# A change to a kernel

A Trainium2 kernel in raw Bass. Each change is traced through the code before it is run; then its result is given, and at the end why.

## The inputs

From the reference program:

~~~python
kernel_name = 'mk_decoder_postln_d1_seqx_r4_14c534'
~~~

The reference program's inputs, by name, type and shape:

~~~text
x: float32 [4, 512, 256]
ctx_1024: float32 [4, 512, 256]
L0_attn_Wq: float32 [256, 128]
L0_attn_Wk: float32 [256, 128]
L0_attn_Wg1: float32 [256, 16]
L0_attn_Wg2: float32 [16, 128]
L0_attn_Wv: float32 [256, 256]
L0_attn_Wg: float32 [256, 256]
L0_attn_bg: float32 [256]
L0_attn_Wo: float32 [256, 256]
L0_xattn_W_q: float32 [256, 256]
L0_xattn_W_k: float32 [256, 256]
L0_xattn_W_v: float32 [256, 256]
L0_xattn_W_o: float32 [256, 256]
L0_xattn_b_o: float32 [256]
L0_ffn_W_r: float32 [256, 256]
L0_ffn_W_k: float32 [256, 256]
L0_ffn_W_v: float32 [256, 256]
L0_ffn_mu_r: float32 [256]
L0_ffn_mu_k: float32 [256]
~~~

## The kernel

This version passes the check below. Parts that the changes do not touch are left out, as marked.

~~~python
from contextlib import ExitStack
import concourse.bass as bass
from concourse import mybir
ALU = mybir.AluOpType
ACT = mybir.ActivationFunctionType
F32 = mybir.dt.float32
BF16 = mybir.dt.bfloat16
AX = mybir.AxisListType
P = 128
B, S, D = 4, 512, 256
H = 16
DK, DV = 8, 16
HD = 16
ND = D // P
NT = S // P
NG = H // 4
EPS = 1e-5
LAG = 6
SLOTS_K = [0, 0, 1, 1, 0, 2]
SLOTS_Q = [0, 1, 0, 1, 2, 0]
VQ = 8
VE = DV // VQ
RQ = DV // 4
NS = 16 * len(SLOTS_K)
NR = NS + 3
LAST = B - 1
STEPS = range(-2, B + 2)
def stages(s):
    return [x if 0 <= x < B else None for x in (s + 2, s + 1, s, s - 1, s - 2)]
SIDE_USES = {
# ... lines 31 to 38 left out
def gate_slot(r):
    return 10 if r >= 2 else 9
def decay_slot(s):
    return (6, 3) if s < 0 else (7, 0)
def scan_quarter(s, e):
    return 27 + 3 * e // 2 if s == -1 else 29 + 34 * e // 15
SCANS = {s: {scan_quarter(s, e): e for e in range(DV)} for s in STEPS}
SUM_QUARTERS = {s: {(35, 41, 47, 54)[q] if s == -1 else (40, 48, 57, 66)[q]: q for q in range(RQ)} for s in STEPS}
def value_feature(k):
    return 8 * (k // 8) + 2 * (k % 4) + k % 8 // 4
def scan_bank(s, name):
    return 7 if s < 0 else 0
MAXIMA = {}
# ... lines 52 to 59 left out
PARTS = {(2, 1): ("b", 1), (5, 1): ("b", 2), (10, 1): ("b", 3), (14, 2): ("o", 0)}
ROWS = {(2, 3): ("b", 1), (5, 3): ("b", 2), (10, 3): ("b", 3), (15, 0): ("o", 0)}
TAIL = [("ty0", 0), ("ty1", 2), ("ty2", 3), ("ty3", 4), ("tt0", 1), ("tt1", 5), ("tr0", 6), ("tf0", 0),
        ("tr1", 2), ("tf1", 3), ("tw0", 4), ("tw1", 1)]
FIRST_SUMS = {(14, 2): 0, (14, 3): 1, (15, 0): 2, (15, 2): 3}
def number_uses():
    uses, signals, at = {}, {}, {}
    def use(name, batch, bank):
        if batch is None:
            return
        uses[bank] = uses.get(bank, 0) + 1
        if name not in ("o0", "o1"):
            signals[bank] = signals.get(bank, 0) + 1
        at[name, batch] = (bank, uses[bank], signals.get(bank, 0))
    use("wkg", 0, 2)
    for s in STEPS:
        stage = dict(zip("robfe", stages(s)))
        r = stage["r"]
        for n in range(H):
            for i in range(NT):
                q = SUM_QUARTERS[s].get(NT * n + i)
                if q in (0, 2):
                    use(f"o{q // 2}", stage["r"], scan_bank(s, "o"))
                if r is not None and n == gate_slot(r) and i % 2 == 1:
                    use(f"gz{i // 2}", r, 1)
                if r is not None and (n, i) == decay_slot(s):
                    use("decay", r, 5 if s < 0 else 2)
                if (n, i) in SIDE_USES:
# ... lines 88 to 95 left out
                use(f"s{n}.{i}", stage["b"], 5 + i % 2)
                if n % 4 == 1 and i == 0:
                    use(f"pv{n // 4}", stage["b"], 7)
    for name, bank in TAIL:
        use(name, LAST, bank)
    return at
USES = number_uses()
BANK = {name: use[0] for (name, _), use in USES.items()}
FIRST = 1
def count(per, b, n):
    return b * per + (n + FIRST)
def build(nc, t):
    ctx = ExitStack()
    with ctx:
        def sb(name, shape, dt=F32):
            return ctx.enter_context(nc.sbuf_tensor(name, shape, dt))
        counting = []
        def sem(name):
            counting.append(ctx.enter_context(nc.semaphore(name)))
            return counting[-1]
        banks = [ctx.enter_context(nc.psum_tensor(f"bank{i}", [P, 512], F32)) for i in range(8)]
        full = [sem(f"bank{i}_full") for i in range(8)]
        free = [sem(f"bank{i}_free") for i in range(8)]
        wq = sb("wq", [P, ND, P])
        wk = sb("wk", [P, ND, P])
        wg1T = sb("wg1T", [16, D])
        wkg = sb("wkg", [P, ND, P])
        hsum = sb("hsum", [P, ND * H])
        wg2 = sb("wg2", [16, P])
        wv = sb("wv", [P, ND, D])
        wg = sb("wg", [P, ND, D])
        bg = sb("bg", [P, ND])
        wo = sb("wo", [P, ND, D])
        xwq = sb("xwq", [P, ND, D])
        xwk = sb("xwk", [P, ND, D])
        xwv = sb("xwv", [P, ND, D])
        xwo = sb("xwo", [P, NG, D])
        xbo = sb("xbo", [P, D])
        fwr = sb("fwr", [P, ND, D])
        fwk = sb("fwk", [P, ND, D])
        fwv = sb("fwv", [P, ND, D])
        mur = sb("mur", [P, ND])
        muk = sb("muk", [P, ND])
        hsel = sb("hsel", [P, 2, 32])
        mavg = sb("mavg", [P, P])
        ident = sb("ident", [P, P])
        identb = sb("identb", [P, P], BF16)
# ... lines 143 to 151 left out
        W = sb("W", [P, DV, S])
# ... lines 153 to 156 left out
        x1b = sb("x1b", [P, 2, NT, D])
        x1T = sb("x1T", [P, ND, S])
        full32 = sb("full32", [P, ND, S])
        parts = sb("parts", [P, 3, ND, S], BF16)
        cT = sb("cT", [P, ND, S])
        KS = sb("KS", [NR, H, S], BF16)
        QS = sb("QS", [NR, H, S], BF16)
        Vs = sb("Vs", [P, NT, H, 32])
        MX = sb("MX", [P, H * NT])
        MR = sb("MR", [P, 2, 16])
        MP = sb("MP", [P, 8, 16], BF16)
        mrow = sb("mrow", [48, P], BF16)
        PT = sb("PT", [P, 2, NT, S])
        den = sb("den", [P, S])
        OT = sb("OT", [P, NG, S])
        x2 = sb("x2", [P, NT, D])
        x2T = sb("x2T", [P, ND, S + 1])
        xr = sb("xr", [P, ND, S])
        xk = sb("xk", [P, ND, S])
        ka = sb("ka", [P, ND, S])
        rl = sb("rl", [P, NT, D])
        sq = xk
        ra = xr[:, :, :].rearrange("p a (t n) -> p (a t) n", n=D)
        y3 = rl
        za = x1T[:, :, :].rearrange("p a (t n) -> p (a t) n", n=D)
        st = [sb(f"st{n}", [P, NT, 6]) for n in range(3)]
        mv = [sb(f"mv{n}", [P, NT, 2]) for n in range(3)]
        rs = [sb(f"rs{n}", [P, NT]) for n in range(3)]
        w_in = ctx.enter_context(nc.semaphore("w_in"))
        w2_in = ctx.enter_context(nc.semaphore("w2_in"))
        cst = ctx.enter_context(nc.semaphore("cst"))
        ks_set = ctx.enter_context(nc.semaphore("ks_set"))
        xT_in = sem("xT_in"); xt_in = sem("xt_in"); cT_in = sem("cT_in")
        v_32 = sem("v_32"); v_out = sem("v_out"); u_dve = sem("u_dve"); u_pool = sem("u_pool")
        v_in = [sem(f"v_in{q}") for q in range(VQ)]
        v_sum = ctx.enter_context(nc.semaphore("v_sum")); kz_abs = sem("kz_abs"); kz_exp = sem("kz_exp"); kz_ln = sem("kz_ln")
        kz_ls = sem("kz_ls");
        z_abs = sem("z_abs"); z_exp = sem("z_exp"); z_ln = sem("z_ln"); z_ls = sem("z_ls"); z_sig = sem("z_sig")
        gate_z = sem("gate_z")
        s_done = sem("s_done"); p_done = sem("p_done"); r_done = sem("r_done")
        o_sq = sem("o_sq"); o_rs = sem("o_rs"); o_gate = sem("o_gate"); gated = sem("gated")
        st_done = [sem(f"st{n}_done") for n in range(3)]
        mv_done = [sem(f"mv{n}_done") for n in range(3)]
        ve_done = [sem(f"ve{n}_done") for n in range(3)]
        rs_done = [sem(f"rs{n}_done") for n in range(3)]
        x1_done = sem("x1_done"); x1b_done = sem("x1b_done")
        K_hi = sem("K_hi"); K_r1 = sem("K_r1"); K_mid = sem("K_mid"); K_lo = sem("K_lo"); K_out = sem("K_out")
        Q_hi = sem("Q_hi"); Q_r1 = sem("Q_r1"); Q_mid = sem("Q_mid"); Q_lo = sem("Q_lo"); Q_out = sem("Q_out")
        K_in = [sem(f"K_in{g}") for g in range(NG)]
        Q_in = [sem(f"Q_in{g}") for g in range(NG)]
        m_step = sem("m_step"); m_parts = sem("m_parts"); m_in = sem("m_in")
        pv_done = sem("pv_done"); d_sh = sem("d_sh"); d_ln = sem("d_ln"); d_inv = sem("d_inv"); normal = sem("normal")
        x2_done = sem("x2_done"); mix_p = sem("mix_p"); mix_done = sem("mix_done")
        r_abs = sem("r_abs"); r_exp = sem("r_exp"); r_ln = sem("r_ln"); r_ls = sem("r_ls"); r_sig = sem("r_sig")
        ka2 = sem("ka2"); f_mul = sem("f_mul"); x3_done = sem("x3_done"); o_out = sem("o_out")
        l_ln = sem("l_ln"); l_rs = sem("l_rs")
        loads = [(wv, "wv"), (wg1T, "wg1T"), (wg2, "wg2"), (wq, "wq"), (wk, "wk"), (wg, "wg"),
                 (bg, "bg"), (ident, "ident"), (mur, "mur"), (muk, "muk"), (hsel, "hsel"), (mavg, "mavg")]
        loads2 = [(xwk, "xwk"), (wo, "wo"), (xwq, "xwq"), (xwv, "xwv"), (xwo, "xwo"),
                  (fwr, "fwr"), (fwk, "fwk"), (fwv, "fwv")]
        W_ALL = 16 * len(loads)
        W2_ALL = 16 * (len(loads2) + 1)
        CST = 9
        out_v = t["out"].rearrange("b (t p) d -> b p t d", p=P)
        xtok_v = t["x"].rearrange("b (t p) d -> b p t d", p=P)
        def full_of(name, b):
            bank, _, signal = USES.get((name, b), (0, 0, 0))
            return full[bank], signal + FIRST
        def free_for(name, b):
            bank, use, _ = USES[name, b]
            return free[bank], use - 1 + FIRST
        def read(name, b):
            bank, use, _ = USES[name, b]
            return free[bank], use + FIRST
        def bank_of(name, b):
            return BANK[name] if b is None else USES[name, b][0]
        def filled(name, b=None):
            return full[bank_of(name, b)]
        def emptied(name, b=None):
            return free[bank_of(name, b)]
        def bank(name, b=None):
            return banks[bank_of(name, b)]
        def tokens(name):
            return bank(name)[:, :].rearrange("p (t n) -> p t n", t=2)
        def product_of(r, e):
            if r == 0:
                return u_dve, e + 1 + FIRST
            made = DV // 2 * (r - 1) + e // 2 + 1
            return (u_dve, DV + made + FIRST) if e % 2 else (u_pool, made + FIRST)
        def values_in(queue, r, q):
            heads = t["v_rows"][r].rearrange("t (h q e) n -> q (t h) (e n)", q=VQ, e=VE)
            queue.dma_start(W[:, VE * q:VE * q + VE, :], heads[q].unsqueeze(1).broadcast_to([H, DK, VE * S])).then_inc(v_in[q], 16)
        def halves(name):
            return bank(name)[:, :].rearrange("p (m n) -> p m n", m=2)
        block = ctx.enter_context(nc.Block())
        @block.sync
        def _(sp):
# ... lines 254 to 258 left out
            sp.dma_start(cT[:, :, :], t["cT"][0]).then_inc(cT_in, 16)
            for dst, name in loads2:
                sp.dma_start(dst[tuple(slice(None) for _ in dst.shape)], t[name]).then_inc(w2_in, 16)
            sp.dma_start(xbo[:, :], t["xbo"][None, :].broadcast_to([P, D])).then_inc(w2_in, 16)
            sp.dma_start(xtok[:, :, :], xtok_v[0]).then_inc(xt_in, 16)
            def keys_in(b, g):
                sp.wait_ge(ks_set, 3)
                sp.wait_ge(K_out, count(48, b, 48))
                sp.wait_ge(*full_of(f"s{4 * g + 3}.2", b - 1))
                sp.wait_ge(*full_of(f"s{4 * g + 3}.3", b - 1))
                for s, part in enumerate(SLOTS_K):
                    heads = t["k_parts"][b, part, g // 2].rearrange("(h d) n -> d h n", d=HD)
                    sp.dma_start(KS[HD * s:HD * s + HD, 4 * g:4 * g + 4, :],
                                 heads[:, 4 * (g % 2):4 * (g % 2) + 4, :]).then_inc(K_in[g], 16)
            def queries_in(b, g):
                sp.wait_ge(Q_out, count(48, b, 48))
                sp.wait_ge(*full_of(f"s{4 * g + 3}.2", b - 1))
                sp.wait_ge(*full_of(f"s{4 * g + 3}.3", b - 1))
                for s, part in enumerate(SLOTS_Q):
                    heads = t["q_parts"][b, part, g // 2].rearrange("(h d) n -> d h n", d=HD)
                    sp.dma_start(QS[HD * s:HD * s + HD, 4 * g:4 * g + 4, :],
                                 heads[:, 4 * (g % 2):4 * (g % 2) + 4, :]).then_inc(Q_in[g], 16)
            for s in STEPS:
                r, o, b, f, e = stages(s)
                if b is not None:
                    keys_in(b, NG - 1)
                    queries_in(b, NG - 1)
                if o is not None and b is not None:
                    sp.wait_ge(*full_of("V1", b))
                    sp.dma_start(cT[:, :, :], t["cT"][o]).then_inc(cT_in, 16)
                if e is not None and e < LAST:
                    sp.wait_ge(x3_done, count(NT, e, NT))
                    sp.dma_start(out_v[e], y3[:, :, :]).then_inc(o_out, 16)
                if o is not None:
                    for p, part in enumerate((K_hi, K_mid, K_lo)):
                        sp.wait_ge(part, count(1, o, 1))
                        sp.dma_start(t["k_parts"][o, p].rearrange("t p n -> p t n"), parts[:, p, :, :]).then_inc(K_out, 16)
                    keys_in(o, 0)
                if r is not None:
                    sp.wait_ge(v_32, count(ND, r, ND))
# ... lines 299 to 307 left out
                if o is not None:
                    keys_in(o, 1)
                    for p, part in enumerate((Q_hi, Q_mid, Q_lo)):
                        sp.wait_ge(part, count(1, o, 1))
                        sp.dma_start(t["q_parts"][o, p].rearrange("t p n -> p t n"), parts[:, p, :, :]).then_inc(Q_out, 16)
                    queries_in(o, 0)
                    queries_in(o, 1)
                if r is not None and r + 1 < B:
                    sp.wait_ge(*full_of("gz1", r))
                    sp.dma_start(xT[:, :, :], t["xT"][r + 1]).then_inc(xT_in, 16)
                if o is not None:
                    keys_in(o, 2)
                    queries_in(o, 2)
            for h in range(2):
                sp.wait_ge(x3_done, count(NT, LAST, 2 * h + 2))
                sp.dma_start(out_v[LAST][:, 2 * h:2 * h + 2, :], y3[:, 2 * h:2 * h + 2, :]).then_inc(o_out, 16)
            sp.wait_ge(o_out, 16 * (B + 1) + FIRST)
            sp.wait_ge(v_out, 16 * B + FIRST)
            sp.wait_ge(K_out, 48 * B + FIRST)
            sp.wait_ge(Q_out, 48 * B + FIRST)
        @block.tensor
        def _(pe):
            pe.wait_ge(w_in, W_ALL)
            pe.wait_ge(cst, CST)
            def project(out, w_of, x_of):
                for k in range(ND):
                    ins = pe.matmul(out, w_of(k), x_of(k), start=(k == 0), stop=(k == ND - 1))
                return ins
            def by_feature(name, b, w, m, x):
                pe.wait_ge(*free_for(name, b))
                project(bank(name)[:, :], lambda k: w[:, k, m * P:(m + 1) * P], lambda k: x[:, k, :]).then_inc(filled(name), 1)
            def by_token(name, b, x, w, m, tiles=ND):
                pe.wait_ge(*free_for(name, b))
                for half in range(2):
                    tt = 2 * m + half
                    for k in range(tiles):
                        ins = pe.matmul(bank(name)[:, half * D:(half + 1) * D], x[:, k, tt * P:(tt + 1) * P],
                                        w[:, k, :], start=(k == 0), stop=(k == tiles - 1))
                ins.then_inc(filled(name), 1)
            def turn(name, b, x, m):
                pe.wait_ge(*free_for(name, b))
                for tt in range(NT):
                    ins = pe.transpose(bank(name)[:, tt * P:(tt + 1) * P], x[:, tt, m * P:(m + 1) * P], ident[:, :])
                ins.then_inc(filled(name), 1)
            def reduce_four(a, q):
                g, i = q // 2, q % 2
                pe.wait_ge(p_done, count(DV, a, 4 * q + 4))
                if i == 0:
                    pe.wait_ge(*free_for(f"o{g}", a))
                for j in range(4):
                    ins = pe.matmul(bank(f"o{g}", a)[32 * j:32 * j + 32, :], hsel[:, i, :], W[:, 4 * q + j, :],
                                    start=(i == 0), stop=(i == 1))
                ins.then_inc(r_done, 1)
            def max_rows(b, g):
                pe.wait_ge(m_parts, count(NG, b, g + 1))
                pe.wait_ge(*free_for(f"mr{g}", b))
                pe.transpose(bank(f"mr{g}")[:, 0:P // 2].bitcast(BF16),
                             MP[:, :, :].rearrange("p s n -> p (s n)"), identb[:, :]).then_inc(filled(f"mr{g}"), 1)
            def max_tile(b, h, i):
                if h % 4 == 0 and i == 0:
                    pe.wait_ge(K_in[h // 4], count(96, b, 96))
                    pe.wait_ge(Q_in[h // 4], count(96, b, 96))
                n = f"m{h}.{i}"
                pe.wait_ge(*free_for(n, b))
                pe.matmul(bank(n)[:, :], QS[0:NS, h, i * P:(i + 1) * P], KS[0:NS, h, :],
                          start=True, stop=True).then_inc(filled(n), 1)
            def score_tile(b, n, j):
                g, kt, h = n // 4, n % 4, 4 * (n // 4) + j
                if j == 0 and kt == 0:
                    pe.wait_ge(m_in, count(16 * NG, b, 16 * (g + 1)))
                name = f"s{n}.{j}"
                pe.wait_ge(*free_for(name, b))
                pe.matmul(bank(name)[:, :], KS[0:NR, h, kt * P:(kt + 1) * P], QS[0:NR, h, :],
                          start=True, stop=True).then_inc(filled(name), 1)
            def value_row(b, n):
# ... lines 383 to 390 left out
                for j in range(4):
                    ins = pe.matmul(bank(f"pv{g}")[32 * j:32 * j + 32, :], Vs[:, kt, 4 * g + j, :], PT[:, n % 2, j, :],
                                    start=(kt == 0), stop=(kt == NT - 1))
                ins.then_inc(pv_done, 1)
            def projecting(r, at, sums):
                if at == (3, 2):
# ... lines 397 to 412 left out
            def gated_end(o, at, sums):
# ... lines 414 to 419 left out
                if at == (1, 2):
                    pe.wait_ge(w2_in, W2_ALL)
                    pe.wait_ge(cT_in, count(16, o, 16))
                    by_feature("K0", o, xwk, 0, cT)
                if at == (1, 3):
                    by_feature("K1", o, xwk, 1, cT)
                if at == (4, 0):
                    pe.wait_ge(gated, count(1, o, 1))
                    by_token("gy0", o, oS, wo, 0)
                if at == (4, 1):
                    by_token("gy1", o, oS, wo, 1)
                if at == (6, 1):
                    pe.wait_ge(x1_done, count(NT, o, NT))
                    turn("gt0", o, x1b[:, o % 2, :, :], 0)
                if at == (6, 2):
                    turn("gt1", o, x1b[:, o % 2, :, :], 1)
                if at == (7, 0):
                    pe.wait_ge(*read("gt0", o))
                    pe.wait_ge(*read("gt1", o))
                    by_feature("Q0", o, xwq, 0, x1T)
                if at == (7, 1):
                    by_feature("Q1", o, xwq, 1, x1T)
            def feed_forward(f, at):
                if at == (2, 2):
                    pe.wait_ge(normal, count(NG, f, NG))
                    by_token("y0", f, OT, xwo, 0, NG)
                if at == (3, 0):
                    by_token("y1", f, OT, xwo, 1, NG)
                if at == (5, 3):
                    pe.wait_ge(x2_done, count(NT, f, NT))
                    turn("t0", f, x2, 0)
                if at == (6, 0):
                    turn("t1", f, x2, 1)
                if at == (8, 0):
                    pe.wait_ge(mix_done, count(2, f, 1))
                    by_token("r0", f, xr, fwr, 0)
                if at == (8, 2):
                    by_token("r1", f, xr, fwr, 1)
                if at == (9, 0):
                    pe.wait_ge(mix_done, count(2, f, 2))
                    by_feature("f0", f, fwk, 0, xk)
                if at == (9, 3):
                    by_feature("f1", f, fwk, 1, xk)
                if at == (11, 3):
                    pe.wait_ge(ka2, count(2, f, 2))
                    by_token("w0", f, ka, fwv, 0)
                if at == (12, 3):
                    by_token("w1", f, ka, fwv, 1)
            pe.wait_ge(*free_for("wkg", 0))
            for k in range(ND):
                ins = pe.matmul(bank("wkg", 0)[:, k * P:(k + 1) * P], wg1T[:, k * P:(k + 1) * P], wg2[:, :],
                                start=True, stop=True)
            ins.then_inc(filled("wkg", 0), 1)
            def first_sums(tile):
                name = f"ty{tile}"
                pe.wait_ge(*free_for(name, LAST))
                pe.wait_ge(normal, count(NG, LAST, NG - 1))
                for k in range(NG - 1):
                    pe.matmul(bank(name)[:, 0:D], OT[:, k, tile * P:(tile + 1) * P], xwo[:, k, :],
                              start=(k == 0), stop=False)
            def keep_busy(name, b, times):
                pe.wait_ge(*free_for(name, b))
                for _ in range(times):
                    pe.matmul(bank(name)[:, :].rearrange("p (a n) -> p a n", a=NT), identb[:, :],
                              identb[:, :].unsqueeze(1).broadcast_to([P, NT, P]), start=True, stop=True)
            def tail():
                def turn_half(h):
                    keep_busy(f"tt{h}", LAST, (5, 8)[h])
                    pe.wait_ge(x2_done, count(NT, LAST, 2 * h + 2))
                    for m in range(ND):
                        for tt in range(2):
                            at = m * D + tt * P
                            ins = pe.transpose(bank(f"tt{h}")[:, at:at + P], x2[:, 2 * h + tt, m * P:(m + 1) * P], ident[:, :])
                    ins.then_inc(filled(f"tt{h}"), 1)
                def mixed_half(h):
                    pe.wait_ge(mix_done, count(2, LAST, 2 * h + 1))
                    by_token(f"tr{h}", LAST, xr, fwr, h)
                    pe.wait_ge(mix_done, count(2, LAST, 2 * h + 2))
                    pe.wait_ge(*free_for(f"tf{h}", LAST))
                    for m in range(ND):
                        for k in range(ND):
                            ins = pe.matmul(halves(f"tf{h}")[:, m, :], fwk[:, k, m * P:(m + 1) * P],
                                            xk[:, k, h * D:(h + 1) * D], start=(k == 0), stop=(k == ND - 1))
                    ins.then_inc(filled(f"tf{h}"), 1)
                def out_half(h):
                    pe.wait_ge(ka2, count(2, LAST, h + 1))
                    by_token(f"tw{h}", LAST, ka, fwv, h)
                keep_busy("tt0", LAST, 16)
                pe.wait_ge(normal, count(NG, LAST, NG))
                for tile in range(NT):
                    name = f"ty{tile}"
                    pe.matmul(bank(name)[:, 0:D], OT[:, NG - 1, tile * P:(tile + 1) * P], xwo[:, NG - 1, :],
                              start=False, stop=True).then_inc(filled(name), 1)
                turn_half(0)
# ... lines 514 to 546 left out
        def _(act):
# ... lines 548 to 617 left out
            def gated_end(o, at):
# ... lines 619 to 639 left out
                    act.wait_ge(*read("K1", o))
                    act.wait_ge(Q_out, count(48, o, 0))
                    act.activation(parts[:, 0, :, :], full32[:, :, :], ACT.Copy).then_inc(K_hi, 1)
                if at == (3, 0):
                    act.wait_ge(K_r1, count(1, o, 1))
                    act.activation(parts[:, 1, :, :], full32[:, :, :], ACT.Copy).then_inc(K_mid, 1)
                if at in ((6, 2), (6, 3)):
                    m = at[1] - 2
                    act.wait_ge(*full_of(f"gt{m}", o))
                    act.wait_ge(*full_of("Q1", o - 1))
                    act.activation(x1T[:, m, :], bank(f"gt{m}")[:, :], ACT.Copy).then_inc(emptied(f"gt{m}"), 1)
                if at in ((7, 1), (7, 2)):
                    m = at[1] - 1
                    act.wait_ge(*full_of(f"Q{m}", o))
                    act.wait_ge(K_lo, count(1, o, 1))
                    act.wait_ge(v_out, count(16, min(o + 1, B - 1), 16))
                    act.activation(full32[:, m, :], bank(f"Q{m}")[:, :], ACT.Copy,
                                   scale=float(HD) ** -0.5).then_inc(emptied(f"Q{m}"), 1)
                if at == (7, 2):
                    act.wait_ge(*read("Q0", o))
                    act.wait_ge(*read("Q1", o))
                    act.wait_ge(K_out, count(48, o, 48))
                    act.activation(parts[:, 0, :, :], full32[:, :, :], ACT.Copy).then_inc(Q_hi, 1)
# ... lines 663 to 665 left out
            def feed_forward(f, at):
                if at in ((6, 0), (6, 1)):
                    m = at[1]
                    act.wait_ge(*full_of(f"t{m}", f))
                    act.wait_ge(mix_done, count(2, f, 0))
                    act.activation(x2T[:, m, 1:S + 1], bank(f"t{m}")[:, :], ACT.Copy).then_inc(emptied(f"t{m}"), 1)
                if at in ((8, 1), (8, 3)):
                    m = at[1] // 2
                    act.wait_ge(*full_of(f"r{m}", f))
                    act.wait_ge(o_out, count(16, f, 0))
                    act.activation(rl[:, 2 * m:2 * m + 2, :], tokens(f"r{m}"), ACT.Copy).then_inc(emptied(f"r{m}"), 1)
                if at == (9, 0):
                    act.wait_ge(*read("r1", f))
                    act.wait_ge(x3_done, count(NT, f, 0))
                    act.activation(ra[:, :, :], rl[:, :, :], ACT.Abs).then_inc(r_abs, 1)
                if at == (9, 3):
                    act.wait_ge(r_abs, count(1, f, 1))
                    act.activation(ra[:, :, :], ra[:, :, :], ACT.Exp, scale=-1.0).then_inc(r_exp, 1)
                if at == (10, 2):
                    act.wait_ge(r_exp, count(1, f, 1))
                    act.activation(ra[:, :, :], ra[:, :, :], ACT.Ln, bias=one[:, :]).then_inc(r_ln, 1)
                if at in ((9, 1), (10, 1)):
                    m = at[0] - 9
                    act.wait_ge(*full_of(f"f{m}", f))
                    act.wait_ge(*full_of("w1", f - 1))
                    act.activation(ka[:, m, :], bank(f"f{m}")[:, :], ACT.Relu).then_inc(emptied(f"f{m}"), 1)
                    act.wait_ge(*read(f"f{m}", f))
                    act.activation(ka[:, m, :], ka[:, m, :], ACT.Square).then_inc(ka2, 1)
                if at == (11, 1):
                    act.wait_ge(r_ls, count(1, f, 1))
                    act.activation(ra[:, :, :], ra[:, :, :], ACT.Exp).then_inc(r_sig, 1)
            def max_rows(b, g):
                act.wait_ge(*full_of(f"mr{g}", b))
                act.wait_ge(m_in, count(16 * NG, b, 16 * g))
                act.activation(mrow[:, :], bank(f"mr{g}")[0:48, 0:P // 2].bitcast(BF16), ACT.Copy).then_inc(emptied(f"mr{g}"), 1)
                act.wait_ge(*read(f"mr{g}", b))
                act.dma_start(QS[NS:NR, 4 * g:4 * g + 4, :], mrow[:, :]).then_inc(m_in, 16)
            def exp_tile(b, n, j):
                name = f"s{n}.{j}"
                act.wait_ge(*full_of(name, b))
                if j == 0:
                    act.wait_ge(pv_done, FIRST + max(H * b + n - 1, 0))
                act.activation(PT[:, n % 2, j, :], bank(name)[:, :], ACT.Exp).then_inc(emptied(name), 1)
            def unload(b, g):
                act.wait_ge(pv_done, count(H, b, 4 * (g + 1)))
                act.wait_ge(*full_of("y1", b - 1))
                act.activation(OT[:, g, :], bank(f"pv{g}")[:, :], ACT.Copy).then_inc(emptied(f"pv{g}"), 1)
            def invert(b, g):
                act.wait_ge(d_sh, count(NG, b, g + 1))
                act.activation(den[:, :], den[:, :], ACT.Ln).then_inc(d_ln, 1)
                act.wait_ge(d_ln, count(NG, b, g + 1))
                act.activation(den[:, :], den[:, :], ACT.Exp, scale=-1.0).then_inc(d_inv, 1)
            def tail():
                def inverse_deviation_half(n, h, k):
                    act.wait_ge(mv_done[n], count(1, LAST, h + 1))
                    act.activation(rs[n][:, 2 * h:2 * h + 2], mv[n][:, 2 * h:2 * h + 2, 1], ACT.Ln,
                                   bias=eps[:, :]).then_inc(l_ln, 1)
                    act.wait_ge(l_ln, FIRST + k)
                    act.activation(rs[n][:, 2 * h:2 * h + 2], rs[n][:, 2 * h:2 * h + 2], ACT.Exp, scale=-0.5).then_inc(l_rs, 1)
                def turned(h):
                    act.wait_ge(*full_of(f"tt{h}", LAST))
                    act.wait_ge(mix_done, count(2, LAST, 0))
                    act.activation(x2T[:, :, 1 + h * D:1 + (h + 1) * D], halves(f"tt{h}"), ACT.Copy).then_inc(emptied(f"tt{h}"), 1)
                def squared(h):
                    act.wait_ge(*full_of(f"tf{h}", LAST))
                    act.wait_ge(*full_of("w1", LAST - 1))
                    act.activation(ka[:, :, h * D:(h + 1) * D], halves(f"tf{h}"), ACT.Relu).then_inc(emptied(f"tf{h}"), 1)
                    act.wait_ge(*read(f"tf{h}", LAST))
                    act.activation(ka[:, :, h * D:(h + 1) * D], ka[:, :, h * D:(h + 1) * D], ACT.Square).then_inc(ka2, 1)
                def soft_half(h):
                    z = za[:, 2 * h:2 * h + 2, :]
                    act.wait_ge(*full_of(f"tr{h}", LAST))
                    act.wait_ge(*full_of("Q1", LAST))
                    act.activation(z, halves(f"tr{h}"), ACT.Abs).then_inc(r_abs, 1)
                    act.wait_ge(r_abs, count(1, LAST, h + 1))
                    act.activation(z, z, ACT.Exp, scale=-1.0).then_inc(r_exp, 1)
                    act.wait_ge(r_exp, count(1, LAST, h + 1))
                    act.activation(z, z, ACT.Ln, bias=one[:, :]).then_inc(r_ln, 1)
                def sigmoid_half(h):
                    z = za[:, 2 * h:2 * h + 2, :]
                    act.wait_ge(r_ls, count(1, LAST, h + 1))
                    act.activation(z, z, ACT.Exp).then_inc(r_sig, 1)
# ... lines 748 to 759 left out
            for s in STEPS:
                r, o, b, f, e = stages(s)
                stage = {"r": r, "o": o, "b": b, "f": f, "e": e}
                for n in range(H):
                    group = ((f, NG - 1) if n == 1 else (b, n // 4 - 1)) if n % 4 == 1 else (None, None)
                    for i in range(NT):
                        if i == 0 and group[0] is not None:
                            unload(*group)
                        if r is not None:
                            projecting(r, (n, i), s)
                        if f is not None and f < LAST:
                            feed_forward(f, (n, i))
                        if o is not None:
                            gated_end(o, (n, i))
                        if b is not None:
                            exp_tile(b, n, i)
                        if (n, i) in ROWS and stage[ROWS[n, i][0]] is not None:
                            max_rows(stage[ROWS[n, i][0]], ROWS[n, i][1])
                        if i == 2 and group[0] is not None:
                            invert(*group)
                        if n == 0 and i == 3 and b is not None:
                            for m in range(2):
                                act.wait_ge(*full_of(f"V{m}", b))
                                act.wait_ge(pv_done, count(H, b, 0))
                                act.activation(Vs[:, 2 * m:2 * m + 2, :, 0:HD],
                                               bank(f"V{m}")[:, :].rearrange("p (t h e) -> p t h e", t=2, e=HD),
# ... lines 786 to 788 left out
        def _(dve):
# ... lines 790 to 800 left out
            dve.scalar_tensor_tensor(by_head, hsum[:, :].unsqueeze(2).broadcast_to([P, ND * H, DV]), -1.0 / DV, by_head,
                                     ALU.mult, ALU.add).then_inc(cst, 1)
            dve.memset(Vs[:, :, :, HD:HD + 1], 1.0).then_inc(ks_set, 1)
            dve.memset(Vs[:, :, :, HD + 1:32], 0.0).then_inc(ks_set, 1)
            dve.memset(KS[NS:NR, :, :], -1.0).then_inc(ks_set, 1)
            dve.wait_ge(cst, CST)
            def first_rest(hi, r1, b):
                dve.wait_ge(hi, count(1, b, 1))
                dve.tensor_tensor(full32[:, :, :], full32[:, :, :], parts[:, 0, :, :], ALU.subtract).then_inc(r1, 1)
            def second_rest(mid, lo, b):
                dve.wait_ge(mid, count(1, b, 1))
                dve.tensor_tensor(parts[:, 2, :, :], full32[:, :, :], parts[:, 1, :, :], ALU.subtract).then_inc(lo, 1)
            def statistics(n, src, b, half):
                for tt in (2 * half, 2 * half + 1):
                    ins = dve.bn_stats(st[n][:, tt, :], src[:, tt, :])
                ins.then_inc(st_done[n], 1)
                if half == 0:
                    return
                dve.wait_ge(st_done[n], count(2, b, 2))
                for tt in range(NT):
                    ins = dve.bn_aggr(mv[n][:, tt, :], st[n][:, tt, :])
                ins.then_inc(mv_done[n], 1)
            def norm(n, src, dst, done, b):
                dve.wait_ge(rs_done[n], count(1, b, 1))
                for tt in range(NT):
                    dve.tensor_scalar(dst[:, tt, :], src[:, tt, :], mv[n][:, tt, 0:1], rs[n][:, tt:tt + 1],
                                      ALU.subtract, ALU.mult).then_inc(done, 1)
# ... lines 828 to 872 left out
            def feed_forward(f, at):
                xb = x1b[:, f % 2, :, :]
                if at in ((3, 0), (3, 2)):
                    m = at[1] // 2
                    dve.wait_ge(*full_of(f"y{m}", f))
                    dve.wait_ge(x1b_done, count(1, f, 1))
                    dve.tensor_tensor(xb[:, 2 * m:2 * m + 2, :], tokens(f"y{m}"),
                                      xb[:, 2 * m:2 * m + 2, :], ALU.add).then_inc(emptied(f"y{m}"), 1)
                if at in ((3, 1), (3, 3)):
                    dve.wait_ge(*read(f"y{at[1] // 2}", f))
                    statistics(1, xb, f, at[1] // 2)
                if at == (4, 1):
                    dve.wait_ge(*full_of("t1", f - 1))
                    dve.wait_ge(x3_done, count(NT, f, 0))
                    norm(1, xb, x2, x2_done, f)
                if at == (6, 2):
                    dve.wait_ge(*read("t0", f))
                    dve.wait_ge(*read("t1", f))
                    dve.wait_ge(*full_of("f1", f - 1))
                    dve.wait_ge(*full_of("var", f + 2))
                    dve.tensor_tensor(xk[:, :, :], x2T[:, :, 1:S + 1], x2T[:, :, 0:S], ALU.subtract).then_inc(mix_p, 1)
                if at in ((6, 3), (7, 2)):
                    mu, dst = ((mur, xr), (muk, xk))[at[0] - 6]
                    dve.wait_ge(mix_p, count(1, f, 1))
                    dve.wait_ge(*full_of("r1", f - 1))
                    for m in range(ND):
                        ins = dve.scalar_tensor_tensor(dst[:, m, :], xk[:, m, :], mu[:, m:m + 1], x2T[:, m, 0:S],
                                                       ALU.mult, ALU.add)
                    ins.then_inc(mix_done, 1)
                if at == (10, 3):
                    dve.wait_ge(r_ln, count(1, f, 1))
                    dve.scalar_tensor_tensor(ra[:, :, :], rl[:, :, :], 0.0, ra[:, :, :], ALU.min, ALU.subtract)\
                       .then_inc(r_ls, 1)
                if at in ((12, 1), (13, 1)):
                    m = at[0] - 12
                    dve.wait_ge(r_sig, count(1, f, 1))
                    dve.wait_ge(*full_of(f"w{m}", f))
                    dve.tensor_tensor(ra[:, 2 * m:2 * m + 2, :], tokens(f"w{m}"),
                                      ra[:, 2 * m:2 * m + 2, :], ALU.mult).then_inc(emptied(f"w{m}"), 1)
            def last_norm(e, at):
                if at == (0, 2):
                    dve.wait_ge(*read("w1", e))
                    dve.tensor_tensor(ra[:, :, :], ra[:, :, :], x2[:, :, :], ALU.add).then_inc(f_mul, 1)
                if at in ((0, 3), (1, 0)):
                    dve.wait_ge(f_mul, count(1, e, 1))
                    statistics(2, ra, e, at[0])
                if at == (2, 0):
                    norm(2, ra, y3, x3_done, e)
            def max_tile(b, h, i):
                n = f"m{h}.{i}"
                dve.wait_ge(*full_of(n, b))
                if h % 4 == 0 and i == 0:
                    dve.wait_ge(m_parts, count(NG, b - 1, h // 4 + 1) if b else FIRST)
                dve.tensor_reduce(MX[:, NT * h + i:NT * h + i + 1], bank(n)[:, :], AX.X, ALU.max).then_inc(emptied(n), 1)
            def spread(b, g):
                dve.wait_ge(*read(f"pv{g}", b))
                dve.wait_ge(normal, count(NG, b, g))
                dve.stream_shuffle(den[:, :], OT[:, g, :], [HD] * 32).then_inc(d_sh, 1)
            def normalise(b, g):
                dve.wait_ge(d_inv, count(NG, b, g + 1))
                dve.tensor_tensor(OT[:, g, :], OT[:, g, :], den[:, :], ALU.mult).then_inc(normal, 1)
            def tail():
                xb = x1b[:, LAST % 2, :, :]
                def add_half(h):
                    for tile in (2 * h, 2 * h + 1):
                        dve.wait_ge(*full_of(f"ty{tile}", LAST))
                        dve.wait_ge(x1b_done, count(1, LAST, 1))
                        dve.tensor_tensor(xb[:, tile, :], bank(f"ty{tile}")[:, 0:D], xb[:, tile, :], ALU.add)\
                           .then_inc(emptied(f"ty{tile}"), 1)
                def statistics_half(n, src, h):
                    for tt in (2 * h, 2 * h + 1):
                        ins = dve.bn_stats(st[n][:, tt, :], src[:, tt, :])
                    ins.then_inc(st_done[n], 1)
                    dve.wait_ge(st_done[n], count(2, LAST, h + 1))
                    for tt in (2 * h, 2 * h + 1):
                        ins = dve.bn_aggr(mv[n][:, tt, :], st[n][:, tt, :])
                    ins.then_inc(mv_done[n], 1)
                def norm_half(n, src, dst, done, h, k):
                    dve.wait_ge(l_rs, FIRST + k)
                    dve.wait_ge(mv_done[n], count(1, LAST, h + 1))
                    for tt in (2 * h, 2 * h + 1):
                        dve.tensor_scalar(dst[:, tt, :], src[:, tt, :], mv[n][:, tt, 0:1], rs[n][:, tt:tt + 1],
                                          ALU.subtract, ALU.mult).then_inc(done, 1)
                def difference_half(h):
                    at = h * D
                    dve.wait_ge(*read(f"tt{h}", LAST))
                    dve.wait_ge(*full_of("f1", LAST - 1))
                    dve.tensor_tensor(xk[:, :, at:at + D], x2T[:, :, at + 1:at + 1 + D], x2T[:, :, at:at + D], ALU.subtract)\
                       .then_inc(mix_p, 1)
                def mix_half(mu, dst, h):
                    at = h * D
                    dve.wait_ge(mix_p, count(1, LAST, h + 1))
                    dve.wait_ge(*full_of("r1", LAST - 1))
                    for m in range(ND):
                        ins = dve.scalar_tensor_tensor(dst[:, m, at:at + D], xk[:, m, at:at + D], mu[:, m:m + 1],
                                                       x2T[:, m, at:at + D], ALU.mult, ALU.add)
                    ins.then_inc(mix_done, 1)
                def soft_half(h):
                    z = za[:, 2 * h:2 * h + 2, :]
                    dve.wait_ge(r_ln, count(1, LAST, h + 1))
                    dve.scalar_tensor_tensor(z, halves(f"tr{h}"), 0.0, z, ALU.min, ALU.subtract).then_inc(r_ls, 1)
                def result_half(h):
                    z = za[:, 2 * h:2 * h + 2, :]
                    dve.wait_ge(r_sig, count(1, LAST, h + 1))
                    dve.wait_ge(*full_of(f"tw{h}", LAST))
                    dve.tensor_tensor(z, halves(f"tw{h}"), z, ALU.mult).then_inc(emptied(f"tw{h}"), 1)
                    dve.wait_ge(*read(f"tw{h}", LAST))
                    dve.tensor_tensor(z, z, x2[:, 2 * h:2 * h + 2, :], ALU.add).then_inc(f_mul, 1)
                    dve.wait_ge(f_mul, count(1, LAST, h + 1))
                    statistics_half(2, za, h)
# ... lines 983 to 1029 left out
        def _(pool):
# ... lines 1031 to 1033 left out
            def second_rest(mid, lo, b):
                pool.wait_ge(mid, count(1, b, 1))
                pool.tensor_tensor(parts[:, 2, :, :], full32[:, :, :], parts[:, 1, :, :], ALU.subtract).then_inc(lo, 1)
            def inverse_deviation(n, b):
                pool.wait_ge(mv_done[n], count(1, b, 1))
                pool.tensor_tensor(rs[n][:, :], mv[n][:, :, 1], eps4[:, :], ALU.add).then_inc(ve_done[n], 1)
                pool.wait_ge(ve_done[n], count(1, b, 1))
                pool.tensor_tensor(rs[n][:, :], rs[n][:, :], mhalf[:, :], ALU.pow).then_inc(rs_done[n], 1)
# ... lines 1042 to 1057 left out
            def multiply(r, e):
                pool.wait_ge(s_done, count(DV, r, e + 1))
                if e == 0:
                    pool.wait_ge(*read("gq", r))
                pool.tensor_tensor(W[:, e, :], qT[:, :], W[:, e, :], ALU.mult).then_inc(p_done, 1)
            def gated_end(o, at):
# ... lines 1064 to 1076 left out
                if at == (7, 0):
                    pool.wait_ge(w2_in, W2_ALL)
                    pool.wait_ge(*full_of("gt1", o))
                    pool.tensor_tensor(x1b[:, o % 2, :, :], x1b[:, o % 2, :, :], xbo[:, :].unsqueeze(1).broadcast_to([P, NT, D]),
                                       ALU.add).then_inc(x1b_done, 1)
            def feed_forward(f, at):
                if at == (4, 0):
                    inverse_deviation(1, f)
            def max_parts(b, g):
                pool.wait_ge(*read(f"m{4 * g + 3}.{NT - 2}", b))
                pool.wait_ge(*read(f"m{4 * g + 3}.{NT - 1}", b))
                pool.wait_ge(*full_of(f"mr{(g - 1) % NG}", b if g else b - 1))
                m = MX[:, 16 * g:16 * g + 16]
                ops = [lambda: pool.tensor_tensor(MP[:, 0, :], m, zero[:, :], ALU.add),
                       lambda: pool.tensor_tensor(MR[:, 0, :], m, MP[:, 0, :], ALU.subtract),
                       lambda: pool.tensor_tensor(MP[:, 1, :], MR[:, 0, :], zero[:, :], ALU.add)]
                for k, op in enumerate(ops):
                    op().then_inc(m_step, 1)
                    pool.wait_ge(m_step, count(3 * NG, b, 3 * g + k + 1))
                pool.tensor_tensor(MP[:, 2, :], MR[:, 0, :], MP[:, 1, :], ALU.subtract).then_inc(m_parts, 1)
            for s in STEPS:
                r, o, b, f, e = stages(s)
                stage = {"r": r, "o": o, "b": b, "f": f, "e": e}
                for n in range(H):
                    for i in range(NT):
                        if (n, i) in PARTS and stage[PARTS[n, i][0]] is not None:
                            max_parts(stage[PARTS[n, i][0]], PARTS[n, i][1])
                        if e is not None and e < LAST and (n, i) == (1, 1):
                            inverse_deviation(2, e)
                        if f is not None and f < LAST:
                            feed_forward(f, (n, i))
                        if o is not None:
# ... lines 1109 to 1111 left out
def layouts(i):
    import numpy as np
    def rows(w):
        return np.ascontiguousarray(w.reshape(-1, P, w.shape[1]).transpose(1, 0, 2))
    def by_feature(x):
        return np.ascontiguousarray(x.transpose(0, 2, 1).reshape(B, ND, P, S).transpose(0, 2, 1, 3))
    eh = np.arange(D).reshape(H, DV).T.reshape(-1)
    ve = (DV * np.arange(H)[:, None] + np.array([value_feature(k) for k in range(DV)])[None, :]).reshape(-1)
    xwo = np.zeros((NG, 4, 32, D), np.float32)
    xwo[:, :, :HD] = i["L0_xattn_W_o"].reshape(NG, 4, HD, D)
    hsel = np.zeros((P, 2, 32), np.float32)
    for r in range(P):
        for s in range(2):
            hsel[r, s, 16 * s + r // DK] = 1
    r = np.arange(P)
    mavg = ((r[:, None] % H) == (r[None, :] % H)).astype(np.float32) / DV
    return {
        "x": i["x"], "xT": by_feature(i["x"]), "cT": by_feature(i["ctx_1024"]),
        "wq": rows(i["L0_attn_Wq"]), "wk": rows(i["L0_attn_Wk"]), "wg1T": np.ascontiguousarray(i["L0_attn_Wg1"].T),
        "wg2": i["L0_attn_Wg2"], "wv": rows(i["L0_attn_Wv"][:, ve]),
        "wg": rows(i["L0_attn_Wg"][:, eh]), "bg": np.ascontiguousarray(i["L0_attn_bg"][eh].reshape(ND, P).T),
        "wo": rows(i["L0_attn_Wo"][eh]),
        "xwq": rows(i["L0_xattn_W_q"]), "xwk": rows(i["L0_xattn_W_k"]), "xwv": rows(i["L0_xattn_W_v"]),
        "xwo": np.ascontiguousarray(xwo.reshape(NG, P, D).transpose(1, 0, 2)), "xbo": i["L0_xattn_b_o"],
        "fwr": rows(i["L0_ffn_W_r"].T), "fwk": rows(i["L0_ffn_W_k"].T), "fwv": rows(i["L0_ffn_W_v"].T),
        "mur": np.ascontiguousarray(i["L0_ffn_mu_r"].reshape(ND, P).T),
        "muk": np.ascontiguousarray(i["L0_ffn_mu_k"].reshape(ND, P).T),
        "hsel": hsel, "mavg": mavg,
        "ident": np.eye(P, dtype=np.float32),
    }
def kernel(**inputs):
    import numpy as np
    import concourse.bacc as bacc
    from concourse.bass_utils import run_bass_kernel_spmd
    nc = bacc.Bacc("TRN2", target_bir_lowering=False, num_devices=1)
    arrays, t = {}, {}
    for name, a in layouts({k: np.asarray(v) for k, v in inputs.items()}).items():
        arrays[f"in_{name}"] = np.ascontiguousarray(a)
        t[name] = nc.dram_tensor(f"in_{name}", a.shape, mybir.dt.from_np(a.dtype), kind="ExternalInput").ap()
    for name in ("k_parts", "q_parts"):
        t[name] = nc.dram_tensor(name, (B, 3, ND, P, S), BF16, kind="Internal").ap()
    t["v_rows"] = nc.dram_tensor("v_rows", (B, ND, P, S), F32, kind="Internal").ap()
    t["out"] = nc.dram_tensor("out_0", (B, S, D), F32, kind="ExternalOutput").ap()
# ... lines 1155 to 1158 left out
~~~

## The check

Each version is built for the chip and then run in the instruction-level simulator with its race detector on. The run must end, and the outputs must be finite and agree with the reference within bounds. A version can fail by a data race, a semaphore race, a deadlock, NaN or inf, wrong values, a read of memory that it has not written, or a refusal by the build. The simulator fills memory that was never written with NaN and refuses most reads of bytes that still belong to an earlier tile.

## Change 1, to the kernel above

~~~diff
--- before.py
+++ after.py
@@ -118,10 +118,8 @@
         free = [sem(f"bank{i}_free") for i in range(8)]
         wq = sb("wq", [P, ND, P])
         wk = sb("wk", [P, ND, P])
-        wg1T = sb("wg1T", [16, D])
         wkg = sb("wkg", [P, ND, P])
         hsum = sb("hsum", [P, ND * H])
-        wg2 = sb("wg2", [16, P])
         wv = sb("wv", [P, ND, D])
         wg = sb("wg", [P, ND, D])
         bg = sb("bg", [P, ND])
@@ -130,6 +128,7 @@
         xwk = sb("xwk", [P, ND, D])
         xwv = sb("xwv", [P, ND, D])
         xwo = sb("xwo", [P, NG, D])
+        xwd = sb("xwd", [P, ND, D])
         xbo = sb("xbo", [P, D])
         fwr = sb("fwr", [P, ND, D])
         fwk = sb("fwk", [P, ND, D])
@@ -178,6 +177,8 @@
         sq = xk
         ra = xr[:, :, :].rearrange("p a (t n) -> p (a t) n", n=D)
         y3 = rl
+        OD = x1T
+        wg1T, wg2 = PT[0:16, 0, 0, 0:D], PT[0:16, 0, 1, 0:P]
         za = x1T[:, :, :].rearrange("p a (t n) -> p (a t) n", n=D)
         st = [sb(f"st{n}", [P, NT, 6]) for n in range(3)]
         mv = [sb(f"mv{n}", [P, NT, 2]) for n in range(3)]
@@ -205,14 +206,14 @@
         K_in = [sem(f"K_in{g}") for g in range(NG)]
         Q_in = [sem(f"Q_in{g}") for g in range(NG)]
         m_step = sem("m_step"); m_parts = sem("m_parts"); m_in = sem("m_in")
-        pv_done = sem("pv_done"); d_sh = sem("d_sh"); d_ln = sem("d_ln"); d_inv = sem("d_inv"); normal = sem("normal")
+        pv_done = sem("pv_done"); d_sh = sem("d_sh"); d_ln = sem("d_ln"); d_inv = sem("d_inv"); normal = sem("normal"); dense = [sem(f"dense{g}") for g in range(NG)]
         x2_done = sem("x2_done"); mix_p = sem("mix_p"); mix_done = sem("mix_done")
         r_abs = sem("r_abs"); r_exp = sem("r_exp"); r_ln = sem("r_ln"); r_ls = sem("r_ls"); r_sig = sem("r_sig")
         ka2 = sem("ka2"); f_mul = sem("f_mul"); x3_done = sem("x3_done"); o_out = sem("o_out")
         l_ln = sem("l_ln"); l_rs = sem("l_rs")
         loads = [(wv, "wv"), (wg1T, "wg1T"), (wg2, "wg2"), (wq, "wq"), (wk, "wk"), (wg, "wg"),
                  (bg, "bg"), (ident, "ident"), (mur, "mur"), (muk, "muk"), (hsel, "hsel"), (mavg, "mavg")]
-        loads2 = [(xwk, "xwk"), (wo, "wo"), (xwq, "xwq"), (xwv, "xwv"), (xwo, "xwo"),
+        loads2 = [(xwk, "xwk"), (wo, "wo"), (xwq, "xwq"), (xwv, "xwv"), (xwo, "xwo"), (xwd, "xwd"),
                   (fwr, "fwr"), (fwk, "fwk"), (fwv, "fwv")]
         W_ALL = 16 * len(loads)
         W2_ALL = 16 * (len(loads2) + 1)
@@ -270,6 +271,12 @@
                     heads = t["k_parts"][b, part, g // 2].rearrange("(h d) n -> d h n", d=HD)
                     sp.dma_start(KS[HD * s:HD * s + HD, 4 * g:4 * g + 4, :],
                                  heads[:, 4 * (g % 2):4 * (g % 2) + 4, :]).then_inc(K_in[g], 16)
+            def heads_together(b, g):
+                sp.wait_ge(normal, count(NG, b, g + 1))
+                sp.wait_ge(*full_of("Q1", b + 1))
+                for j in range(4):
+                    at = 64 * (g % 2) + HD * j
+                    sp.dma_start(OD[at:at + HD, g // 2, :], OT[32 * j:32 * j + HD, g, :]).then_inc(dense[g], 16)
             def queries_in(b, g):
                 sp.wait_ge(Q_out, count(48, b, 48))
                 sp.wait_ge(*full_of(f"s{4 * g + 3}.2", b - 1))
@@ -286,6 +293,8 @@
                 if o is not None and b is not None:
                     sp.wait_ge(*full_of("V1", b))
                     sp.dma_start(cT[:, :, :], t["cT"][o]).then_inc(cT_in, 16)
+                if f is not None and f < LAST:
+                    heads_together(f, 3)
                 if e is not None and e < LAST:
                     sp.wait_ge(x3_done, count(NT, e, NT))
                     sp.dma_start(out_v[e], y3[:, :, :]).then_inc(o_out, 16)
@@ -315,6 +324,9 @@
                 if r is not None and r + 1 < B:
                     sp.wait_ge(*full_of("gz1", r))
                     sp.dma_start(xT[:, :, :], t["xT"][r + 1]).then_inc(xT_in, 16)
+                if b is not None and b < LAST:
+                    for g in range(3):
+                        heads_together(b, g)
                 if o is not None:
                     keys_in(o, 2)
                     queries_in(o, 2)
@@ -441,10 +453,11 @@
                     by_feature("Q1", o, xwq, 1, x1T)
             def feed_forward(f, at):
                 if at == (2, 2):
-                    pe.wait_ge(normal, count(NG, f, NG))
-                    by_token("y0", f, OT, xwo, 0, NG)
+                    for g in range(NG):
+                        pe.wait_ge(dense[g], count(64, f, 64))
+                    by_token("y0", f, OD, xwd, 0)
                 if at == (3, 0):
-                    by_token("y1", f, OT, xwo, 1, NG)
+                    by_token("y1", f, OD, xwd, 1)
                 if at == (5, 3):
                     pe.wait_ge(x2_done, count(NT, f, NT))
                     turn("t0", f, x2, 0)
@@ -646,7 +659,7 @@
                 if at in ((6, 2), (6, 3)):
                     m = at[1] - 2
                     act.wait_ge(*full_of(f"gt{m}", o))
-                    act.wait_ge(*full_of("Q1", o - 1))
+                    act.wait_ge(*full_of("y1", o - 2))
                     act.activation(x1T[:, m, :], bank(f"gt{m}")[:, :], ACT.Copy).then_inc(emptied(f"gt{m}"), 1)
                 if at in ((7, 1), (7, 2)):
                     m = at[1] - 1
@@ -708,7 +721,8 @@
                 act.activation(PT[:, n % 2, j, :], bank(name)[:, :], ACT.Exp).then_inc(emptied(name), 1)
             def unload(b, g):
                 act.wait_ge(pv_done, count(H, b, 4 * (g + 1)))
-                act.wait_ge(*full_of("y1", b - 1))
+                if b:
+                    act.wait_ge(dense[g], count(64, b - 1, 64))
                 act.activation(OT[:, g, :], bank(f"pv{g}")[:, :], ACT.Copy).then_inc(emptied(f"pv{g}"), 1)
             def invert(b, g):
                 act.wait_ge(d_sh, count(NG, b, g + 1))
@@ -1132,7 +1146,7 @@
         "wg": rows(i["L0_attn_Wg"][:, eh]), "bg": np.ascontiguousarray(i["L0_attn_bg"][eh].reshape(ND, P).T),
         "wo": rows(i["L0_attn_Wo"][eh]),
         "xwq": rows(i["L0_xattn_W_q"]), "xwk": rows(i["L0_xattn_W_k"]), "xwv": rows(i["L0_xattn_W_v"]),
-        "xwo": np.ascontiguousarray(xwo.reshape(NG, P, D).transpose(1, 0, 2)), "xbo": i["L0_xattn_b_o"],
+        "xwd": rows(i["L0_xattn_W_o"]), "xwo": np.ascontiguousarray(xwo.reshape(NG, P, D).transpose(1, 0, 2)), "xbo": i["L0_xattn_b_o"],
         "fwr": rows(i["L0_ffn_W_r"].T), "fwk": rows(i["L0_ffn_W_k"].T), "fwv": rows(i["L0_ffn_W_v"].T),
         "mur": np.ascontiguousarray(i["L0_ffn_mu_r"].reshape(ND, P).T),
         "muk": np.ascontiguousarray(i["L0_ffn_mu_k"].reshape(ND, P).T),
~~~

### Trace

**Step 1. The hunks in order.**
- `wg1T` and `wg2` lose their own tensors (1024 + 512 bytes per partition).
- `xwd` `[P, ND, D]` is new, 2048 bytes.
- `OD = x1T` is an alias. `wg1T` and `wg2` become slices of `PT`.
- `dense[0..3]` are new semaphores, made by `sem`.
- `loads2` gains `xwd`.
- `heads_together(b, g)` on sync issues four DMAs from `OT` to `OD`. It is called for (f, 3) early in a step and for (b, 0..2) late in it.
- PE `y0`/`y1` read `OD` and `xwd` and wait on `dense` instead of `normal`.
- ACT's write of `x1T` waits on `y1` of o-2 instead of `Q1` of o-1.
- `unload` waits on `dense[g]` of b-1 instead of `y1` of b-1.
- `layouts` gains `xwd`.

**Step 2. Aliases on PT.** `PT` is F32 `[P, 2, NT, S]`. `PT[0:16, 0, 0, 0:D]` is [16, 256] and `PT[0:16, 0, 1, 0:P]` is [16, 128], on disjoint bytes with start partition 0. The load loop uses `dst.shape` and slices `dst` again, and access patterns offer both (`xb[:, tile, :]` slices one again). The `wkg` matmuls read them after `pe.wait_ge(w_in, W_ALL)`, with `W_ALL` still 16·12. The first printed writer of `PT` is `exp_tile(0, 0, 0)`, after `full_of("s0.0", 0)`. That matmul follows `wkg` on PE, and the Trainium skill's TensorE page says matmuls complete in program order. The overwrite is therefore ordered. `PT` in the omitted parts cannot be judged.

**Step 3. Space and semaphores.** Net growth is 2048 - 1536 = 512 bytes. The total cannot be formed because tensor declarations are left out. Printed semaphores come to under 110 with `dense`, below the 256 on the core, of which some are reserved.

**Step 4. Is the packing right?** Head 4g+j occupies `OT` rows 32j..32j+15 of group g. The dense feature is 64g+16j+e. The destination is partition 64(g%2)+16j+e, index g//2.
- g=0, j=0: partitions 0..15, index 0, features 0..15.
- g=1, j=2: partitions 96..111, index 0, features 96..111.
- g=3, j=3: partitions 112..127, index 1, features 240..255.

All 2·128 rows are covered, so nothing read is unwritten. `rows(W_o)` puts row 128k+p at `[p, k]`, the same order. The padding and denominator rows of `OT` are dropped; `xwo` had zeros there. `by_token` defaults to `tiles=ND`, which is 2 and matches `OD` and `xwd`. Both sides of each DMA are [16, 512] F32, with partitions in dim 0.

**Step 5. Counts on dense.** Four DMAs of 16 give 64 per batch. `count(64, 0, 64)` is 65 and `count(64, 2, 64)` is 193, with the initial one that `FIRST` assumes for `counting` semaphores. Could batch 1's increments meet a batch 0 wait early? Batch 1's DMA waits for `normal` of (1, g), whose data comes from `unload(1, g)`, which waits `dense[g]` ≥ 65. All 64 increments of batch 0 have landed by then.

**Step 6. OD writes against the Q projections.** At step 0: b=0, o=1. ACT fills `x1T` for o=1 at (6,2) and (6,3), and PE reads it at (7,0) and (7,1). `heads_together(0, 0..2)` waits `full_of("Q1", 1)`, so both reads are complete and the ACT writes precede them. At step 1, `heads_together(0, 3)` has the same wait. At step 2, b=2 waits `Q1` of 3, which exists. b=3 is excluded by `b < LAST`, and f=3 by `f < LAST`.

**Step 7. The next x1T write.** At step 1, o=2 waits `full_of("y1", 0)`. PE issues `y1` of f=0 at (3,0), before (6,2), and it completes after `y0` and after all four `dense` waits. This orders ACT after both the DMA writes and the `OD` reads. At step 2, o=3 waits `y1` of 1.

Does removing the `Q1` wait lose anything for o=1? `full_of("y1", -1)` falls back to value 1 and is already met. ACT itself waited `full_of("Q1", 0)` at (7,2) of step -1, before evacuating that bank. The same engine and order cover every later o. For o=0 there is no earlier user.

**Step 8. The tail.** The tail writes `za`, which is `x1T`, for LAST. `soft_half` waits `full_of("tr{h}", LAST)`. PE issues `tr` after `y1` of f=2 at step 3, so the last `OD` read is complete. The LAST batch still reads `OT` and `xwo` after `normal`, and `xwo` is still loaded.

**Step 9. OT reuse.** `unload(b, g)` overwrites `OT[:, g, :]`. Its earlier readers are the DVE shuffle and multiply, finished before `normal`, and the DMAs. All 64 on `dense[g]` means the transfers completed; the skill's DMA page says the full count signals landed data. PE no longer reads `OT` for batches below LAST, so dropping the `y1` wait leaves no such reader. With b=0 nothing came before. `unload(3, 3)` at step 4 waits 193, raised by `heads_together(2, 3)` in step 3.

**Step 10. Deadlock through sync, early call.** PE at (2,2) needs `dense[3]` of f. Ahead on sync stand `keys_in(b, 3)`, `queries_in(b, 3)` with scores of b-1, and the `cT` load after `V1`. `K0` at (1,2) already needs that load. Then `heads_together(f, 3)` waits the fourth `normal` of f, which `y0` formerly awaited at this same place, and an old `Q1`. ACT's part, `unload` at (1,0) and `invert` at (1,2), needs only `dense[3]` of f-1, raised a step earlier. None of these needs `y0`.

**Step 11. Deadlock through sync, late call.** `keys_in(o, 2)` now stands behind `normal` of (b, 2). ACT's part of that comes at n=13 of the same step. `PARTS` places o's group 0 at (14,2), then b's group 1 at (2,1) and group 2 at (5,1) in the next step, so group 2 maxima need `K_in[2]` later. `unload(b, 2)` uses `dense[2]` of b-1, already issued. The DVE slot of `normalise` is left out, but its inputs do not depend on `K_in[2]` of o.

**Step 12. xwd.** It is counted in `W2_ALL`, now 16·(9+1). PE waits for this at (1,2) for o, before the first `y0` at step 1. Sync issues the load during the prologue.

**Step 13. Weighing.** No fault appears in the printed lines. The riskiest new access is the DMA into `OD`, which shares bytes with `x1T`. It is closed before by `full_of("Q1", b + 1)` and after by `full_of("y1", o - 2)`. The remaining doubt is SBUF space and unprinted uses of `PT` or `x1T`. The forecast is that the version passes.

Verdict before the run: it passes the check (chance of passing: 86 in 100).

### Result

The version passed the check. It also gave the right result on a Trainium2 chip.

## Why change 1 passed

A near version deadlocked:

~~~text
DeadlockException: Deadlock detected!
simulate(): machine quiescent with 8 timeline(s) still parked — deadlock:
  Core 0: PE waits for SP, SP waits for DVE, DVE waits for PE.
  Core 0: PE is stuck at I-1392 (EventSemaphore, just before kernel.py:346): cT_in (Sem122) is 33 and must be >= 49. SP I-420 (DMACopy, kernel.py:297) would add 16, but comes 5 instructions after I-414, where SP is stuck; 1 more instruction would add to it.
  Core 0: SP is stuck at I-414 (EventSemaphore, just before kernel.py:279): normal (Sem192) is 4 and must be >= 5. DVE I-4673 (TensorTensor, kernel.py:947) would add 1, but comes 4 instructions after I-4666, where DVE is stuck; 12 more instructions would add to it.
[cut]
~~~

From that version to this one:

~~~diff
--- before.py
+++ after.py
@@ -291,9 +291,9 @@
                     keys_in(b, NG - 1)
                     queries_in(b, NG - 1)
-                if f is not None and f < LAST:
-                    heads_together(f, 3)
                 if o is not None and b is not None:
                     sp.wait_ge(*full_of("V1", b))
                     sp.dma_start(cT[:, :, :], t["cT"][o]).then_inc(cT_in, 16)
+                if f is not None and f < LAST:
+                    heads_together(f, 3)
                 if e is not None and e < LAST:
                     sp.wait_ge(x3_done, count(NT, e, NT))
~~~

The riskiest spot is the order of two entries in sync's queue. `heads_together(f, 3)` stands after `sp.dma_start(cT[:, :, :], t["cT"][o])`. The near version had it before.

There, in step 1 (o=2, b=1, f=0), SP stopped at `sp.wait_ge(normal, count(NG, b, g + 1))`: 0 + 4 + 1 = 5, with `normal` at 4. The fourth increment comes from `normalise(0, 3)`, likely the message's I-4673. DVE was stuck ahead of it, at I-4666, on work due from PE. PE was stuck at `pe.wait_ge(cT_in, count(16, o, 16))`: 32 + 16 + 1 = 49, with `cT_in` at 33. The missing 16 was SP's I-420, behind I-414. The message states the cycle PE, SP, DVE; which wait held DVE is not printed.

In this version the `cT` load no longer waits for the fourth `normal` of f; within the step it stands behind waits such as `full_of("V1", b)`. PE can pass (1, 2) and feed DVE, and `normal` reaches 5. The deciding rule comes from code and message: each engine issues its own program in order, so a load that PE needs must not stand behind a wait whose producer, through PE, needs that load first.

Data order on `OD` rests on `full_of("Q1", b + 1)` before the DMAs and `full_of("y1", o - 2)` before ACT's next write.

The trace in hindsight. The forecast was right. Step 10 decided the liveness question only in part. It placed the `cT` load ahead of `heads_together(f, 3)` and noted that `K0` needs it, but left out DVE's queue, the third link of the cycle.

Step 10 is false in "needs only `dense[3]` of f-1": for f=0 `if b:` skips that wait, while `unload` needs `pv_done` 17 and `invert` needs `d_sh` 5.

Step 3 is false in "under 110 with `dense`": the printed declarations make 111, still below the 256 on the core, of which some are reserved.

The counts 65 and 193, and steps 6, 7 and 9 on `OD` and `OT`, hold. Steps 2, 3 and 11 left doubts on omitted code: uses of `PT`, the space total, DVE's slot. The build and the simulator pass settle them for the checker; the correct chip result agrees.

To carry over. When a new wait goes into a DMA-issuing queue, list the loads queued behind it and check whether the wait's producer, traced through every engine's in-order queue, needs one of them first.
